# A change to a kernel

A Trainium2 kernel in raw Bass. Each change is traced through the code before it is run; then its result is given, and at the end why.

## The inputs

The reference program's inputs, by name, type and shape:

~~~text
x: float32 [1250, 512]
src: int32 [41250]
dst: int32 [41250]
edge_attr_512: float32 [41250, 512]
L0_gnn_virt_h: float32 [1, 512]
L0_gnn_virt_edge_index: int32 [2, 1]
L0_gnn_Wq: float32 [512, 512]
L0_gnn_Wk: float32 [512, 512]
L0_gnn_Wv: float32 [512, 512]
L0_gnn_bn_gamma: float32 [512]
L0_gnn_bn_beta: float32 [512]
L0_mix_w_qkv: float32 [512, 1536]
L0_mix_w_out: float32 [512, 512]
L0_mix_b_out: float32 [512]
L0_ffn_gate_w: float32 [8, 512]
L0_ffn_w1: float32 [8, 512, 128]
L0_ffn_b1: float32 [8, 128]
L0_ffn_w2: float32 [8, 128, 512]
L0_ffn_b2: float32 [8, 512]
L0_ffn_sw1: float32 [512, 512]
L0_ffn_sb1: float32 [512]
L0_ffn_sw2: float32 [512, 512]
L0_ffn_sb2: float32 [512]
L1_gnn_Wm: float32 [512, 512]
L1_gnn_bm: float32 [512]
L1_gnn_Wu: float32 [512, 1024]
L1_gnn_bu: float32 [512]
L1_gnn_gamma: float32 [512]
L1_gnn_beta: float32 [512]
L1_mix_qkv_w: float32 [1536, 512]
L1_mix_qkv_b: float32 [1536]
L1_mix_out_w: float32 [512, 512]
L1_mix_out_b: float32 [512]
L1_mix_ln_gamma: float32 [512]
L1_mix_ln_beta: float32 [512]
L1_ffn_attn_w: float32 [512, 1]
L1_ffn_attn_b: float32 [1]
L1_ffn_gate_w: float32 [512, 8]
L1_ffn_gate_b: float32 [8]
L1_ffn_w1: float32 [8, 512, 256]
L1_ffn_b1: float32 [8, 256]
L1_ffn_w2: float32 [8, 256, 512]
L1_ffn_b2: float32 [8, 512]
~~~

## The kernel

This version passes the check below. Parts that the changes do not touch are left out, as marked.

~~~python
import concourse.bass as bass
from concourse import mybir
from contextlib import ExitStack
import numpy as np
F32 = mybir.dt.float32
F32R = mybir.dt.float32r
BF16 = mybir.dt.bfloat16
FP16 = mybir.dt.float16
I32 = mybir.dt.int32
U32 = mybir.dt.uint32
U16 = mybir.dt.uint16
ALU = mybir.AluOpType
ACT = mybir.ActivationFunctionType
AX = mybir.AxisListType
ds = bass.ds
N = 1250
D = 512
# ... lines 18 to 20 left out
P = 125
NT = N // P
NP = NT // 2
KT = D // 128
EC = 128
GC = 6
# ... lines 27 to 30 left out
EPS = 1e-5
class Kernel:
    def __init__(self, nc, ctx):
        self.nc, self.ctx = nc, ctx
        self.banks = ctx.enter_context(nc.psum_tensor("banks", [128, 8, 512], F32))
        self.sems = []
    def sem(self, name):
        self.sems.append(self.nc.alloc_semaphore(name=name))
        return self.sems[-1]
    def clear(self):
        self.nc.clear_and_free_semaphores(self.sems)
        self.nc.all_engine_barrier()
# ... lines 43 to 49 stand in the diff
        def sb(name, shape, dt):
            return ctx.enter_context(nc.sbuf_tensor(name, shape, dt))
        SW = 418
        idx_i = sb("idx_i", [128, 2, G * GC], I32)
# ... lines 54 to 71 left out
        ct = sb("ct", [128, 3 * SW], F32)
# ... lines 73 to 78 left out
        s_hi = [k.sem(f"s_hi{c}") for c in range(GC)]
        s_lo = [k.sem(f"s_lo{c}") for c in range(GC)]
        s_oh = [k.sem(f"s_oh{c}") for c in range(GC)]
        s_use = [k.sem(f"s_use{c}") for c in range(GC)]
# ... lines 83 to 88 stand in the diff
        block = ctx.enter_context(nc.Block())
        edge_h = edge_attr.rearrange("(c p) f -> c p f", p=EC)
        def visits(eng, t):
            v0 = eng.value_load(tab[0:1, 0, ds(t, 1)], min_val=0, max_val=NT * G)
            v1 = eng.value_load(tab[0:1, 1, ds(t, 1)], min_val=1, max_val=NT * G)
            return v0, v1
        @block.sync
        def _(sp):
            sp.dma_start(idx_i[:, 0, :], src).then_inc(s_idx, 16)
            sp.dma_start(idx_i[:, 1, :], dst).then_inc(s_idx, 16)
            sp.wait_ge(s_tab, 1)
            with sp.Fori(0, NT) as t:
                v0, v1 = visits(sp, t)
                shift = sp.value_load(tab[0:1, 2, ds(t, 1)], min_val=0, max_val=2 * NT * G)
# ... lines 103 to 109 left out
        def _(pool):
# ... lines 111 to 129 left out
            with pool.Fori(0, NT) as t:
                v0, v1 = visits(pool, t)
                with pool.Fori(v0, v1) as v:
                    for c in POOL_LO:
                        pool.wait_ge(s_hi[c], v + 1)
                        pool.wait_ge(s_use[c], v + 1)
                        pool.tensor_tensor(e_lo[:, c, :], raw[:, c, :], e_hi[:, c, :].bitcast(F32),
# ... lines 137 to 142 stand in the diff
            with act.Fori(0, NT) as t:
                v0, v1 = visits(act, t)
                with act.Fori(v0, v1) as v:
                    for c in range(GC):
                        act.wait_ge(s_raw[c], v * 16 + 16)
                        act.wait_ge(s_use[c], v + 1)
# ... lines 149 to 154 stand in the diff
                               banks[:P, 4:6, 0:4 * P])
                act.copy(counts[:, ds(t, 1), 8:NT, :].rearrange("p t a f -> p (t a f)"),
                               banks[:P, 6, 0:2 * P]).then_inc(s_tre, 1)
        @block.vector
        def _(dve):
# ... lines 160 to 164 left out
            dg = dst_f[:, :].rearrange("p (g c) -> p g c", c=GC)
            dve.tensor_reduce(gext[:, 0, :], dg, AX.X, ALU.max).then_inc(s_prep, 1)
            dve.tensor_reduce(gext[:, 1, :], dg, AX.X, ALU.min, negate=True).then_inc(s_prep, 1)
            dve.wait_ge(s_all, 1)
            dve.wait_ge(s_iota, 1)
            step = [5]
            def link(ins):
                step[0] += 1
                ins.then_inc(s_prep, 1)
                dve.wait_ge(s_prep, step[0])
# ... lines 175 to 200 left out
            with dve.Fori(0, NT) as t:
                v0, v1 = visits(dve, t)
                shift = dve.value_load(tab[0:1, 2, ds(t, 1)], min_val=0, max_val=2 * NT * G)
                with dve.Fori(v0, v1) as v:
                    g = dve.snap(nc.s_assert_within(v + shift - NT * G, 0, G - 1))
                    for c in range(GC):
                        chunk = ds(g * GC + c, 1)
                        dve.wait_ge(s_use[c], v + 1)
                        dve.tensor_scalar(oh_s[:, c, :], iota_s[:, :], src_f[:, chunk], None, ALU.is_equal)
                        tile_nodes = iota_t[:, ds(t, 1), :].rearrange("p a f -> p (a f)")
                        dve.tensor_scalar(oh_d[:, c, :], tile_nodes, dst_f[:, chunk], None, ALU.is_equal)
                        dve.tensor_scalar(oh_db[:, c, :], tile_nodes, dst_f[:, chunk], None,
                                          ALU.is_equal).then_inc(s_oh[c], 1)
                        if c not in POOL_LO:
                            dve.wait_ge(s_hi[c], v + 1)
# ... lines 216 to 221 stand in the diff
            for c in range(GC):
                pe.sem_inc(s_use[c], 1)
            pe.sem_inc(s_tr, 1)
            pe.wait_ge(s_tab, 1)
            with pe.Fori(0, NT) as t:
                v0, v1 = visits(pe, t)
                pe.wait_ge(s_ct, t + 1)
# ... lines 229 to 232 left out
                with pe.Fori(v0, v1) as v:
# ... lines 234 to 245 left out
                pe.matmul(banks[:P, 3, :], zero_b[:, 0:P], zero_b[:, :], start=False, stop=True).then_inc(s_fin, 1)
                pe.wait_ge(s_ct, t + 2)
# ... lines 248 to 252 left out
class Weights:
    def __init__(self, k, sb, name, pieces, stages=2):
        self.pieces, self.stages = [], stages
# ... lines 256 to 259 left out
        self.stage = sb(f"{name}_stage", [128, stages, STAGE], F32)
        self.s_in = [k.sem(f"s_{name}_w_in{b}") for b in range(stages)]
        self.s_hi = k.sem(f"s_{name}_w_hi")
        self.s_lo = k.sem(f"s_{name}_w_lo")
    def view(self, n):
        hi = self.pieces[n][1]
        rows, size = hi.shape[0], hi.free_size()
        flat = self.stage[:rows, n % self.stages, 0:size]
        return flat if len(hi.shape) == 2 else flat.rearrange("p (a b) -> p a b", b=hi.shape[-1])
    def load(self, sp, *chosen):
        for n, ((dram, r, rows), _, _) in enumerate(self.pieces):
            if n >= self.stages:
                sp.wait_ge(self.s_lo, n - self.stages + 1)
            if callable(dram):
                dram = dram(*chosen)
            if rows:
                dram = dram[:, r:r + rows]
            sp.dma_start(self.view(n), dram).then_inc(self.s_in[n % self.stages], 16)
    def high(self, act):
        for n, (_, hi, _) in enumerate(self.pieces):
            act.wait_ge(self.s_in[n % self.stages], 16 * (n // self.stages + 1))
            act.copy(hi, self.view(n)).then_inc(self.s_hi, 1)
    def low(self, dve):
        for n, (_, hi, lo) in enumerate(self.pieces):
            dve.wait_ge(self.s_hi, n + 1)
            dve.tensor_tensor(lo, self.view(n), hi.bitcast(F32), ALU.subtract).then_inc(self.s_lo, 1)
    def split(self, pool):
        for n, (_, hi, lo) in enumerate(self.pieces):
            pool.wait_ge(self.s_in[n % self.stages], 16 * (n // self.stages + 1))
            pool.tensor_copy(hi, self.view(n)).then_inc(self.s_hi, 1)
            pool.wait_ge(self.s_hi, n + 1)
            pool.tensor_tensor(lo, self.view(n), hi.bitcast(F32), ALU.subtract).then_inc(self.s_lo, 1)
    def wait(self, pe, pieces=None):
        pe.wait_ge(self.s_lo, pieces or len(self.pieces))
def product(pe, out, lhs, rhs, at, terms, first=True, last=True):
# ... lines 295 to 301 left out
class Normed:
    def __init__(self, k, sb, name, x, mean, rstd, ident, bank, affine=None):
        self.k, self.x, self.mean, self.rstd, self.ident, self.bank = k, x, mean, rstd, ident, bank
# ... lines 305 to 316 left out
    def rows(self, dve, i):
        pair = i % NP if isinstance(i, int) else dve.snap(self.k.nc.s_assert_within(i % NP, 0, NP - 1))
        for h in range(2):
# ... lines 320 to 323 left out
            if self.affine:
                gamma, beta = self.affine
# ... lines 326 to 331 left out
    def transposes(self, pe, i):
        for h in range(2):
            pe.wait_ge(self.s_xn, 2 * i + h + 1)
            for c in range(KT):
                ins = pe.transpose(self.k.banks[:, self.bank + h, c * P:(c + 1) * P],
                                   self.xn[:, h, c * 128:(c + 1) * 128], self.ident[:P, :P])
            ins.then_inc(self.s_xt, 1)
# ... lines 339 to 345 left out
    def low(self, dve, i):
        for h in range(2):
            dve.wait_ge(self.s_xt, 2 * i + h + 1)
            dve.wait_ge(self.s_hi, 2 * i + h + 1)
            dve.tensor_tensor(self.lo[:, :, h, :], self.psum(h), self.hi[:, :, h, :].bitcast(F32),
                              ALU.subtract).then_inc(self.s_lo, 1)
    def wait(self, pe, i):
        pe.wait_ge(self.s_lo, 2 * i + 2)
# ... lines 354 to 357 left out
def chain(eng, sem, start=0):
    n = [start]
    def link(ins):
        n[0] += 1
        ins.then_inc(sem, 1)
        eng.wait_ge(sem, n[0])
    return link
def statistics(k, name, x, mean, rstd, again=None):
    nc = k.nc
    with ExitStack() as ctx:
        stats = ctx.enter_context(nc.sbuf_tensor(f"{name}_stats", [P, NT, nc.vector.BN_STATS_DIM], F32))
        mv = ctx.enter_context(nc.sbuf_tensor(f"{name}_mv", [P, NT, 2], F32))
        var = ctx.enter_context(nc.sbuf_tensor(f"{name}_var", [P, 2, NT], F32))
        s_bn = k.sem(f"s_{name}_bn")
        s_ag = k.sem(f"s_{name}_ag")
        s_st = k.sem(f"s_{name}_st")
        s_sq = k.sem(f"s_{name}_sq")
        block = ctx.enter_context(nc.Block())
# ... lines 376 to 397 left out
        def _(act):
            act.wait_ge(s_st, 2)
            act.activation(var[:, 1, :], var[:, 0, :], ACT.Sqrt).then_inc(s_sq, 1)
            if again is not None:
                act.wait_ge(s_st, 6)
                act.activation(var[:, 1, :], var[:, 0, :], ACT.Sqrt).then_inc(s_sq, 1)
def attention_phase(k, x, y, mean, rstd, counts, ident, Wq, Wk, Wv):
    nc = k.nc
    banks = k.banks
    with ExitStack() as ctx:
        def sb(name, shape, dt):
            return ctx.enter_context(nc.sbuf_tensor(name, shape, dt))
# ... lines 410 to 412 left out
        with ExitStack() as inner:
            def sbi(name, shape, dt):
                return inner.enter_context(nc.sbuf_tensor(name, shape, dt))
# ... lines 416 to 419 left out
            late = Weights(k, sbi, "aq", [(Wq.rearrange("(c p) f -> p c f", p=128), wq[0][:], wq[1][:])])
# ... lines 421 to 432 left out
            def _(sp):
                w.load(sp)
                late.load(sp)
            @block.gpsimd
            def _(pool):
                pool.memset(vs[:, :, :, DH:DH + 1], 1.0).then_inc(s_one, 1)
                late.split(pool)
# ... lines 440 to 502 left out
        on = sb("on", [P, 2, D // 2], F32)
        xt = Normed(k, sb, "att", x, mean, rstd, ident, 0)
# ... lines 505 to 517 left out
        block = ctx.enter_context(nc.Block())
        rows = ((0, 64), (64, 128))
# ... lines 520 to 683 left out
    nc, banks = k.nc, k.banks
    with ExitStack() as ctx:
        def sb(name, shape, dt):
            return ctx.enter_context(nc.sbuf_tensor(name, shape, dt))
        row = sb("bn_row", [P, 2, D], F32)
        sq = sb("bn_sq", [P, 2, D], F32)
        inv = sb("bn_inv", [P, 3, D], F32)
        s_row = k.sem("s_bnr")
# ... lines 692 to 694 left out
        s_u = k.sem("s_bnu")
# ... lines 696 to 699 left out
        block = ctx.enter_context(nc.Block())
# ... lines 701 to 703 left out
        def _(sp):
            sp.dma_start(row[:, 0, :], gamma.partition_broadcast(P)).then_inc(s_row, 16)
            sp.dma_start(row[:, 1, :], beta.partition_broadcast(P)).then_inc(s_row, 16)
# ... lines 707 to 717 left out
        def _(act):
            with act.Fori(0, NP) as i:
                for h in range(2):
                    act.wait_ge(s_d, 2 * i + h + 1)
                    act.wait_ge(s_u, 2 * i + h + 1)
                    act.activation(sq[:, h, :], tile(y, 2 * i + h), ACT.Square).then_inc(s_s, 1)
            act.wait_ge(s_c, 1)
            act.activation(inv[:, 1, :], inv[:, 0, :], ACT.Sqrt).then_inc(s_v, 1)
# ... lines 726 to 745 left out
        def _(pool):
            with pool.Fori(0, NP) as i:
                for h in range(2):
                    pool.wait_ge(s_o, 4 * i + 3 + h)
                    pool.tensor_tensor(tile(y, 2 * i + h), tile(y, 2 * i + h), tile(x, 2 * i + h),
                                       ALU.add).then_inc(s_p, 1)
def mix_phase(k, name, x, y, mean, rstd, ident, mask, head_cols, head_rows, wqkv, qkv_b, q_cols, wout, out_b, affine=None, base=None):
    nc, banks = k.nc, k.banks
    with ExitStack() as ctx:
        def sb(nm, shape, dt):
            return ctx.enter_context(nc.sbuf_tensor(f"{name}_{nm}", shape, dt))
        def sem(nm):
            return k.sem(f"s_{name}_{nm}")
# ... lines 759 to 763 left out
        rows = sb("rows", [P, 5, D], F32)
        s_row = sem("row")
        gb = (rows[:, 3, :], rows[:, 4, :]) if affine else None
        bias = qkv_b is not None
        with ExitStack() as inner:
            def sbi(nm, shape, dt):
                return inner.enter_context(nc.sbuf_tensor(nm, shape, dt))
# ... lines 771 to 814 left out
            def _(pool):
                pool.memset(ones[:, :], 1.0).then_inc(s_one, 1)
                late.split(pool)
# ... lines 818 to 853 left out
            def _(act):
                w.high(act)
                xt.high(act, 0)
                with act.Fori(0, NP) as i:
                    for h in range(2):
# ... lines 859 to 861 left out
                        else:
                            act.wait_ge(s_kp, 2 * i + h + 1)
                            src = banks[:P, 2 + h, :]
# ... lines 865 to 942 left out
        xt = Normed(k, sb, f"{name}q", x, mean, rstd, ident, 0, gb)
# ... lines 944 to 950 left out
        block = ctx.enter_context(nc.Block())
# ... lines 952 to 1066 left out
        def _(pool):
            pool.sem_inc(s_y, 2)
            with pool.Fori(0, NP) as i:
                for h in range(2):
                    t = 2 * i + h
                    if once is not None:
                        pool.wait_ge(s_b, t + 1)
                    pool.wait_ge(s_t, t + 3)
                    pool.tensor_tensor(tile(y, t), tile(y, t), tmp[:, h, :], ALU.add).then_inc(s_y, 1)
def eps_of(name):
    return {"mix0": 1e-6, "mix1": 1e-8}[name]
def flat(a, t):
    return a[:, ds(t, 1), :].rearrange("p a f -> p (a f)")
def plain(a, b, c):
    return a[:, c, :], b[:, c, :]
def experts_phase(k, x, mean, rstd, ident, sel, gate_w, w1, sw1, w2, sw2, b1_cols, b2_rows):
    nc, banks = k.nc, k.banks
    EX, FT = 8, 12
    with ExitStack() as ctx:
        def sb(nm, shape, dt):
            return ctx.enter_context(nc.sbuf_tensor(f"moe_{nm}", shape, dt))
        def sem(nm):
            return k.sem(f"s_moe_{nm}")
# ... lines 1090 to 1101 left out
        late = Weights(k, sb, "moel", [
            (w2.rearrange("e p f -> p e f"), v2[0][:, 0:EX], v2[1][:, 0:EX]),
            (sw2.rearrange("(c p) f -> p c f", p=128), v2[0][:, EX:], v2[1][:, EX:])])
        xt = Normed(k, sb, "moex", x, mean, rstd, ident, 0)
# ... lines 1106 to 1117 left out
        s_ge = sem("ge")
        s_ct = sem("ct")
# ... lines 1120 to 1127 left out
        block = ctx.enter_context(nc.Block())
        LINKS = 22
        order = list(range(EX, FT)) + list(range(EX))
        @block.sync
        def _(sp):
            sp.dma_start(b1[:, :], b1_cols).then_inc(s_bl, 16)
            sp.dma_start(hp[0:EX, :, :].rearrange("p a b -> p (a b)"), sel[:, 0:4 * P]).then_inc(s_bl, 16)
            sp.dma_start(hr[0:EX, :, :].rearrange("p a b -> p (a b)"), sel[:, 4 * P:8 * P]).then_inc(s_bl, 16)
            sp.dma_start(g1[0:EX, 0:2, :, :].rearrange("p a b c -> p (a b c)")[:, 0:EX * 128 - 8 * P],
                         sel[:, 8 * P:EX * 128]).then_inc(s_bl, 16)
            w.load(sp)
            late.load(sp)
        @block.gpsimd
        def _(pool):
            pool.iota(iota8[:, :], [[1, EX]], base=0, channel_multiplier=0,
                      allow_small_or_imprecise_dtypes=True).then_inc(s_c0, 1)
            late.split(pool)
# ... lines 1145 to 1213 left out
        def _(dve):
# ... lines 1215 to 1228 left out
            with dve.Fori(0, NP) as i:
                xt.rows(dve, i + 1)
                n = [0]
                def link(ins):
                    n[0] += 1
                    ins.then_inc(s_gs, 1)
                    dve.wait_ge(s_gs, LINKS * i + n[0])
# ... lines 1236 to 1242 left out
                dve.wait_ge(s_ge, i + 1)
# ... lines 1244 to 1261 left out
                dve.wait_ge(s_ct, i + 1)
# ... lines 1263 to 1266 left out
                dve.tensor_tensor(ctl[0:EX, :, :], tr, cth[0:EX, :, :].bitcast(F32), ALU.subtract).then_inc(s_cc, 1)
                for q in range(FT + 1):
# ... lines 1269 to 1273 left out
                    if q:
                        m, f = q - 1, order[q - 1]
                        dve.wait_ge(s_hh, FT * i + m + 1)
                        dve.tensor_tensor(ht[1][:, f, :, :].rearrange("p h n -> p (h n)"),
                                          (hp if f < EX else hr)[:, m % 2, :],
                                          ht[0][:, f, :, :].bitcast(F32).rearrange("p h n -> p (h n)"),
                                          ALU.subtract).then_inc(s_hl, 1)
                xt.low(dve, i + 1)
                for h in range(2):
# ... lines 1283 to 1289 stand in the diff
            return ctx.enter_context(nc.sbuf_tensor(f"gn_{nm}", shape, dt))
        def sem(nm):
            return k.sem(f"s_gn_{nm}")
        wms = [sb(f"wm{a}", [128, KT, D], F32R) for a in range(2)]
# ... lines 1294 to 1361 stand in the diff
                    product(pe, out, wms, at, feature_tile(f), range(KT), last=False)
                    g = gt[:, :, :].rearrange("p h n -> p (h n)")
# ... lines 1364 to 1412 stand in the diff
                        dve.wait_ge(s_x1, t - 1)
                    dve.tensor_scalar(xf[:, t % 2, :], x[:, t, :], mean[:, t:t + 1], rstd[:, t:t + 1], ALU.subtract,
                                      ALU.mult).then_inc(s_xf, 1)
                if 1 <= t <= NT:
                    dve.wait_ge(s_xh, t)
# ... lines 1418 to 1500 stand in the diff
    with ExitStack() as ctx:
        def sb(nm, shape, dt):
            return ctx.enter_context(nc.sbuf_tensor(f"po_{nm}", shape, dt))
        def sem(nm):
            return k.sem(f"s_po_{nm}")
        chosen = sb("chosen", [1, TOP], I32)
        gcol = sb("gcol", [P, TOP], F32)
        ones = sb("ones", [P, 128], F32)
        with ExitStack() as inner:
            def sbi(nm, shape, dt):
                return inner.enter_context(nc.sbuf_tensor(f"po_{nm}", shape, dt))
# ... lines 1512 to 1515 left out
            xa = sbi("xa", [P, NT, D], F32)
# ... lines 1517 to 1526 left out
            s_in, s_c, s_x, s_m, s_w, s_s = sem("in"), sem("c"), sem("x"), sem("m"), sem("w"), sem("s")
            s_all, s_e, s_pl, s_gl, s_ge, s_gb = sem("all"), sem("e"), sem("pl"), sem("gl"), sem("ge"), sem("gb")
            block = inner.enter_context(nc.Block())
            @block.sync
            def _(sp):
                sp.dma_start(aw[:, :], attn_w.partition_broadcast(P)).then_inc(s_in, 16)
                sp.dma_start(ab[:, :], attn_b.partition_broadcast(P)).then_inc(s_in, 16)
                sp.dma_start(gw[:, :, :], gate_w.rearrange("(c p) e -> p c e", p=128)).then_inc(s_in, 16)
                sp.dma_start(gb[:, :], gate_b.partition_broadcast(1)).then_inc(s_in, 16)
            @block.gpsimd
            def _(pool):
                pool.memset(ones[:, :], 1.0)
                pool.iota(iota8[:, :], [[1, EX]], base=0, channel_multiplier=0,
                          allow_small_or_imprecise_dtypes=True).then_inc(s_c, 1)
                pool.wait_ge(s_s, 4)
                pool.partition_all_reduce(glob[:, :], top[:, 0:1], 128, bass.bass_isa.ReduceOp.max).then_inc(s_all, 1)
            @block.vector
            def _(dve):
                dve.wait_ge(s_in, 64)
                for t in range(NT + 2):
# ... lines 1547 to 1549 left out
                    if t >= 2:
                        dve.wait_ge(s_m, t - 1)
                        dve.tensor_reduce(sc[:, 0, t - 2:t - 1], xw[:, t % 2, :], AX.X, ALU.add).then_inc(s_w, 1)
                    if 1 <= t <= NT:
# ... lines 1554 to 1556 left out
                        dve.tensor_tensor(xw[:, (t - 1) % 2, :], xa[:, t - 1, :], aw[:, :], ALU.mult).then_inc(s_m, 1)
# ... lines 1558 to 1596 left out
            def _(act):
                act.wait_ge(s_s, 5)
                act.activation(sc[:, 1, :], sc[:, 0, :], ACT.Exp, bias=top[:P, 1:2]).then_inc(s_e, 1)
                act.wait_ge(s_s, 10)
                act.activation(r1[:, 2], r1[:, 1], ACT.Exp).then_inc(s_ge, 1)
# ... lines 1602 to 1636 left out
        late = Weights(k, sb, "pol", pieces)
        xt = Normed(k, sb, "pox", x, mean, rstd, ident, 0)
# ... lines 1639 to 1648 left out
        block = ctx.enter_context(nc.Block())
        @block.sync
        def _(sp):
            e = [sp.value_load(chosen[0:1, j:j + 1], min_val=0, max_val=EX - 1) for j in range(TOP)]
            for j in range(TOP):
                sp.dma_start(b1[:, j * HT:(j + 1) * HT], b1_cols[ds(e[j], 1)].rearrange("a p f -> (a p) f"))\
                  .then_inc(s_b1, 16)
            w.load(sp, e)
            late.load(sp, e)
        @block.gpsimd
        def _(pool):
            late.split(pool)
# ... lines 1661 to 1686 left out
        def _(act):
# ... lines 1688 to 1691 left out
            with act.Fori(0, NP) as i:
                for f in range(FT):
# ... lines 1694 to 1698 left out
                    act.copy(ht[0][:, f, :, :].rearrange("p h n -> p (h n)"), hf[:, f % 2, :]).then_inc(s_hh, 1)
                xt.high(act, i + 1)
                for n in range(2 * TOP):
                    act.wait_ge(s_o, 2 * TOP * i + n + 1)
                    act.wait_ge(s_y, 2 * TOP * i + n + 1)
                    act.activation(eo[:, n % 2, :], banks[:P, 4 + n % 2, :], ACT.Gelu).then_inc(s_g, 1)
        @block.vector
        def _(dve):
# ... lines 1707 to 1712 left out
            with dve.Fori(0, NP) as i:
                xt.rows(dve, i + 1)
                for f in range(FT):
                    dve.wait_ge(s_hh, FT * i + f + 1)
                    dve.tensor_tensor(ht[1][:, f, :, :].rearrange("p h n -> p (h n)"), hf[:, f % 2, :],
                                      ht[0][:, f, :, :].bitcast(F32).rearrange("p h n -> p (h n)"),
                                      ALU.subtract).then_inc(s_hl, 1)
                xt.low(dve, i + 1)
                for n in range(2 * TOP):
# ... lines 1722 to 1726 left out
                    dve.scalar_tensor_tensor(flat(x, t), eo[:, n % 2, :], gcol[:, j:j + 1], flat(x, t), ALU.mult,
                                             ALU.add).then_inc(s_y, 1)
def graph_transformer(nc, x_in, src, dst, edge_attr, ident_in, mask_in, head_cols, head_rows, sel_in, mean_in,
                      wq, wk, wv, bn_gamma, bn_beta, mix0_wqkv, mix0_wout, mix0_bout,
                      f0_gate, f0_w1, f0_sw1, f0_w2, f0_sw2, f0_b1, f0_b2,
                      gn_wm, gn_wu, gn_bias, gn_gamma, gn_beta,
                      mix1_wqkv, mix1_b, mix1_bq, mix1_wout, mix1_bout, mix1_gamma, mix1_beta,
                      f1_attn_w, f1_attn_b, f1_gate_w, f1_gate_b, f1_w1, f1_b1, f1_w2, f1_b2, out):
    counts_d = nc.dram_tensor("edge_counts", [NT, P, NT, P], U16).ap()
    esum_d = nc.dram_tensor("edge_sums", [NT, P, D], F32).ap()
    with ExitStack() as ctx:
        k = Kernel(nc, ctx)
        ident = k.keep("ident", [128, 128], F32)
        mask = k.keep("mask", [128, 128], F32)
        ones_n = k.keep("ones_n", [128, 128], F32)
# ... lines 1742 to 1747 stand in the diff
        with ExitStack() as outer:
            counts = outer.enter_context(nc.sbuf_tensor("counts", [P, NT, NT, P], U16))
            with ExitStack() as inner:
                esum = inner.enter_context(nc.sbuf_tensor("esum", [P, NT, D], F32))
                with nc.Block() as block:
                    @block.sync
                    def _(sp):
                        sp.dma_start(ident[:, :], ident_in).then_inc(s_const, 16)
# ... lines 1756 to 1762 stand in the diff
                        for t in range(NT):
                            sp.dma_start(counts_d[t], counts[:, t, :, :]).then_inc(s_store, 16)
                            sp.dma_start(esum_d[t], esum[:, t, :]).then_inc(s_store, 16)
                        sp.wait_ge(s_store, 2 * NT * 16)
        with ExitStack() as rows:
            x = rows.enter_context(nc.sbuf_tensor("rows_x", [P, NT, D], F32))
            y = rows.enter_context(nc.sbuf_tensor("rows_y", [P, NT, D], F32))
            with ExitStack() as inner:
                counts = inner.enter_context(nc.sbuf_tensor("counts_back", [P, NT, NT, P], U16))
                with nc.Block() as block:
                    @block.sync
                    def _(sp):
                        for t in range(NT):
                            sp.dma_start(x[:, t, :], x_in[t * P:(t + 1) * P, :]).then_inc(s_x, 16)
                            sp.dma_start(counts[:, t, :, :], counts_d[t]).then_inc(s_x, 16)
                        sp.wait_ge(s_x, 2 * NT * 16)
                statistics(k, "st0", x, mean, rstd)
                attention_phase(k, x, y, mean, rstd, counts, ident, wq, wk, wv)
            batchnorm_phase(k, x, y, ones_n, bn_gamma, bn_beta)
            k.clear()
            mix_phase(k, "mix0", x, y, mean, rstd, ident, mask, head_cols, head_rows, mix0_wqkv, None, None, mix0_wout, mix0_bout)
            x, y = y, x
            statistics(k, "st1", x, mean, rstd)
            experts_phase(k, x, mean, rstd, ident, sel_in, f0_gate, f0_w1, f0_sw1, f0_w2, f0_sw2, f0_b1, f0_b2)
            k.clear()
# ... lines 1788 to 1794 stand in the diff
            with nc.Block() as block:
                @block.sync
                def _(sp):
                    for t in range(NT):
                        sp.dma_start(out[t * P:(t + 1) * P, :], y[:, t, :]).then_inc(s_out, 16)
                    sp.wait_ge(s_out, NT * 16)
# ... lines 1801 to 1850 left out
~~~

## The check

Each version is built for the chip and then run in the instruction-level simulator with its race detector on. The run must end, and the outputs must be finite and agree with the reference within bounds. A version can fail by a data race, a semaphore race, a deadlock, NaN or inf, wrong values, a read of memory that it has not written, or a refusal by the build. The simulator fills memory that was never written with NaN and refuses most reads of bytes that still belong to an earlier tile.

## Change 1, to the kernel above

~~~diff
--- before.py
+++ after.py
@@ -43,7 +43,7 @@
         self.sems = []
     def keep(self, name, shape, dt):
         return self.ctx.enter_context(self.nc.sbuf_tensor(name, shape, dt))
-def edge_phase(k, src, dst, edge_attr, counts, esum, ident):
+def edge_phase(k, src, dst, edge_attr, counts, esum, deg, ident):
     nc = k.nc
     ctx = ExitStack()
     with ctx:
@@ -83,6 +83,7 @@
         s_fin = k.sem("s_fin")
         s_ct = k.sem("s_ct")
         s_es = k.sem("s_es")
+        s_deg = k.sem("s_deg")
         s_tr = k.sem("s_tr")
         s_tre = k.sem("s_tre")
         banks = k.banks
@@ -137,6 +138,7 @@
                                            ALU.subtract).then_inc(s_lo[c], 1)
         @block.scalar
         def _(act):
+            act.sem_inc(s_deg, 1)
             act.sem_inc(s_ct, 1)
             act.sem_inc(s_tre, 1)
             act.wait_ge(s_tab, 1)
@@ -149,6 +151,7 @@
                         act.copy(e_hi[:, c, :], raw[:, c, :]).then_inc(s_hi[c], 1)
                 act.wait_ge(s_fin, t + 1)
                 act.wait_ge(s_tr, t + 1)
+                act.wait_ge(s_deg, t + 1)
                 act.copy(ct[:P, :].rearrange("p (b f) -> p b f", b=3), banks[:P, 0:3, 0:SW]).then_inc(s_ct, 1)
                 act.wait_ge(s_tr, t + 2)
                 act.copy(counts[:, ds(t, 1), 0:8, :].rearrange("p t (b a) f -> p (t b) (a f)", b=2),
@@ -216,6 +219,8 @@
                             dve.tensor_tensor(e_lo[:, c, :], raw[:, c, :], e_hi[:, c, :].bitcast(F32),
                                               ALU.subtract).then_inc(s_lo[c], 1)
                 dve.wait_ge(s_fin, t + 1)
+                dve.wait_ge(s_ct, t + 2)
+                dve.tensor_reduce(deg[:, ds(t, 1)], ct[:P, :], AX.X, ALU.add).then_inc(s_deg, 1)
                 dve.tensor_copy(esum[:, ds(t, 1), :].rearrange("p a f -> p (a f)"), banks[:P, 3, :]).then_inc(s_es, 1)
         @block.tensor
         def _(pe):
@@ -1283,7 +1288,7 @@
                     dve.wait_ge(s_o, 2 * i + h + 2)
                     dve.tensor_tensor(flat(x, 2 * i + h), flat(x, 2 * i + h), banks[:P, 6 + h, :],
                                       ALU.add).then_inc(s_y, 1)
-def graph_phase(k, x, y, mean, rstd, ident, counts_d, esum_d, wm, wu, bias_rows, gamma, beta):
+def graph_phase(k, x, y, mean, rstd, ident, deg, counts_d, esum_d, wm, wu, bias_rows, gamma, beta):
     nc, banks = k.nc, k.banks
     with ExitStack() as ctx:
         def sb(nm, shape, dt):
@@ -1294,68 +1299,100 @@
         wus = [sb(f"wu{a}", [128, 2 * KT, D], F32R) for a in range(2)]
         wbs = [sb(f"wb{a}", [2, 2, D], F32R) for a in range(2)]
         w = Weights(k, sb, "gn", [(wm.rearrange("(c p) f -> p c f", p=128), wms[0][:], wms[1][:]),
-                                  (wu.rearrange("(c p) f -> p c f", p=128), wus[0][:], wus[1][:]),
                                   (bias_rows, wbs[0][:], wbs[1][:])])
+        late = Weights(k, sb, "gnl", [(wu.rearrange("(c p) f -> p c f", p=128), wus[0][:], wus[1][:])], stages=1)
         xa = [sb(f"xa{a}", [P, NT, D], F32R) for a in range(2)]
         xf = sb("xf", [P, 2, D], F32)
-        ones = sb("ones", [P, 2], F32R)
+        row = late.stage[:P, 0, :].rearrange("p (a f) -> p a f", a=2)
         cin = sb("cin", [P, NT, P], U16)
         ein = sb("ein", [P, D], F32)
         cs = [sb(f"cs{a}", [P, NT, P], F32R) for a in range(2)]
-        dg = sb("dg", [P, 4], F32)
-        ag = sb("ag", [P, D + 2], F32)
+        rd = sb("rd", [P, 3, NT], F32)
+        ag = sb("ag", [P, 2, D + 2], F32)
         at = [sb(f"at{a}", [128, KT, 2, P], F32R) for a in range(2)]
         gt = sb("gt", [2, 2, P], F32R)
         mt = [sb(f"mt{a}", [128, KT, 2, P], F32R) for a in range(2)]
         xt = Normed(k, sb, "gnx", x, mean, rstd, ident, 0)
         og = sb("og", [P, 2, D], F32)
+        stats = sb("stats", [P, NT, nc.vector.BN_STATS_DIM], F32)
+        mv = sb("mv", [P, NT, 2], F32)
+        lr = sb("lr", [P, 3, NT], F32)
+        s_row = sem("row")
         s_xf, s_xh, s_x1 = sem("xf"), sem("xh"), sem("x1")
+        s_rd = sem("rd")
         s_in = [sem(f"in{a}") for a in range(2)]
         s_ch, s_cl = sem("ch"), sem("cl")
         s_ag = sem("ag")
-        s_dg = sem("dg")
+        s_e1 = sem("e1")
+        s_e2 = sem("e2")
         s_at = sem("at")
         s_ah, s_al = sem("ah"), sem("al")
-        s_mp, s_mh, s_ml = sem("mp"), sem("mh"), sem("ml")
-        s_u, s_ge, s_gx = sem("u"), sem("ge"), sem("gx")
+        s_mp = sem("mp")
+        s_mh, s_ml = sem("mh"), sem("ml")
+        s_u = sem("u")
+        s_ge = sem("ge")
+        s_gx, s_go = sem("gx"), sem("go")
+        s_bs, s_yb = sem("bs"), sem("yb")
+        s_ln, s_sq, s_f1, s_f2 = sem("ln"), sem("sq"), sem("f1"), sem("f2")
         block = ctx.enter_context(nc.Block())
-        LINKS = 6
+        def tile_of(eng, n):
+            return n % NT if isinstance(n, int) else eng.snap(nc.s_assert_within(n % NT, 0, NT - 1))
         @block.sync
         def _(sp):
+            def load(n):
+                t = tile_of(sp, n)
+                sp.wait_ge(s_cl, n + 1)
+                sp.dma_start(cin[:, :, :], counts_d[ds(t, 1), :, :, :].rearrange("t p a d -> (t p) a d")).then_inc(s_in[0], 16)
+                sp.wait_ge(s_e1, n + 1)
+                sp.dma_start(ein[:, :], esum_d[ds(t, 1), :, :].rearrange("t p f -> (t p) f")).then_inc(s_in[1], 16)
+            load(0)
             w.load(sp)
-            with sp.Fori(0, NT) as t:
-                sp.wait_ge(s_cl, t + 1)
-                sp.dma_start(cin[:, :, :], counts_d[ds(t, 1), :, :, :].rearrange("t p a d -> (t p) a d")).then_inc(s_in[0], 16)
-                sp.wait_ge(s_dg, LINKS * t + 1)
-                sp.dma_start(ein[:, :], esum_d[ds(t, 1), :, :].rearrange("t p f -> (t p) f")).then_inc(s_in[1], 16)
+            late.load(sp)
+            load(1)
+            load(2)
+            late.wait(sp)
+            sp.dma_start(row[:, 0, :], gamma.partition_broadcast(P)).then_inc(s_row, 16)
+            sp.dma_start(row[:, 1, :], beta.partition_broadcast(P)).then_inc(s_row, 16)
+            with sp.Fori(0, NP) as i:
+                load(2 * i + 3)
+                load(2 * i + 4)
+        @block.gpsimd
+        def _(pool):
+            late.split(pool)
+            pool.wait_ge(s_row, 32)
+            with pool.Fori(0, NT) as t:
+                pool.tensor_tensor(flat(y, t), flat(y, t), row[:, 1, :], ALU.add).then_inc(s_yb, 1)
         @block.tensor
         def _(pe):
+            def sums(n, h):
+                pe.wait_ge(s_cl, n + 2)
+                pe.wait_ge(s_e1, n + 1)
+                for c in range(NT):
+                    for m, (a, b) in enumerate(((0, 0), (0, 1), (1, 0))):
+                        ins = pe.matmul(banks[:P, 2 + h, :], cs[a][:, c, :], xa[b][:, c, :], start=c == 0 and m == 0,
+                                        stop=c == NT - 1 and m == 2)
+                ins.then_inc(s_ag, 1)
             pe.sem_inc(xt.s_used, 1)
             pe.sem_inc(s_ag, 1)
+            pe.sem_inc(s_at, 2)
+            pe.sem_inc(s_mp, 1)
+            pe.sem_inc(s_u, 1)
+            pe.wait_ge(s_x1, NT)
+            for n in range(2):
+                sums(n, n)
             xt.transposes(pe, 0)
-            pe.wait_ge(s_x1, NT + 1)
             w.wait(pe)
             with pe.Fori(0, NP) as i:
-                xt.wait(pe, i)
-                xt.transposes(pe, i + 1)
+                pe.wait_ge(s_ge, 2 * i + 1)
                 for h in range(2):
-                    pe.wait_ge(s_cl, 2 * i + h + 2)
-                    pe.wait_ge(s_dg, LINKS * (2 * i + h) + 1)
-                    for n in range(NT):
-                        for m, (a, b) in enumerate(((0, 0), (0, 1), (1, 0))):
-                            pe.matmul(banks[:P, 2, :], cs[a][:, n, :], xa[b][:, n, :], start=n == 0 and m == 0,
-                                      stop=n == NT - 1 and m == 2)
-                    for n in range(NT):
-                        for a in range(2):
-                            ins = pe.matmul(banks[:P, 3, 0:2], cs[a][:, n, :], ones[:, :], start=n == 0 and a == 0,
-                                            stop=n == NT - 1 and a == 1)
-                    ins.then_inc(s_ag, 1)
-                    pe.wait_ge(s_dg, LINKS * (2 * i + h + 1) + 1)
-                    pe.wait_ge(s_al, 2 * i + h + 1)
+                    pe.wait_ge(s_e2, 2 * i + h + 1)
                     for c in range(KT):
-                        pe.transpose(banks[:, 4, c * P:(c + 1) * P], ag[:, c * 128:(c + 1) * 128], ident[:P, :P])
-                    pe.transpose(banks[0:2, 5, 0:P], ag[:, D:D + 2], ident[:P, :P]).then_inc(s_at, 1)
-                pe.wait_ge(s_al, 2 * i + 3)
+                        pe.transpose(banks[:, 4 + h, c * P:(c + 1) * P], ag[:, h, c * 128:(c + 1) * 128], ident[:P, :P])
+                    if h == 0:
+                        pe.wait_ge(s_ml, i * KT + 2)
+                    pe.transpose(banks[0:2, 6 + h, 0:P], ag[:, h, D:D + 2], ident[:P, :P]).then_inc(s_at, 1)
+                sums(2 * i + 2, 0)
+                pe.wait_ge(s_al, 2 * i + 2)
                 for f in range(KT):
                     pe.wait_ge(s_ml, i * KT + f + 1)
                     out = banks[:, 6 + f % 2, 0:2 * P]
@@ -1364,49 +1401,74 @@
                     for a in range(2):
                         ins = pe.matmul(out, wbs[a][:, 0, f * 128:(f + 1) * 128], g, start=False, stop=a == 1)
                     ins.then_inc(s_mp, 1)
+                sums(2 * i + 3, 1)
+                xt.wait(pe, i)
+                xt.transposes(pe, i + 1)
+                late.wait(pe)
+                pe.wait_ge(s_ml, (i + 1) * KT + 2)
                 for h in range(2):
-                    if h == 0:
-                        pe.wait_ge(s_ml, (i + 1) * KT + 2)
-                    pe.wait_ge(s_ge, 2 * i + h + 1)
-                    out = banks[:P, 5, :]
+                    out = banks[:P, 4 + h, :]
                     product(pe, out, xt.parts(), wus, half_of(h), range(KT), last=False)
                     product(pe, out, mt, wus, lambda a, b, c: (a[:, c, h, :], b[:, KT + c, :]), range(KT), first=False,
                             last=False)
                     for a in range(2):
                         ins = pe.matmul(out, gt[:, h, :], wbs[a][:, 1, :], start=False, stop=a == 1)
                     ins.then_inc(s_u, 1)
-                pe.wait_ge(s_u, 2 * i + 2)
-                pe.wait_ge(s_ge, 2 * i + 3)
+                pe.wait_ge(s_u, 2 * i + 3)
                 pe.sem_inc(xt.s_used, 1)
         @block.scalar
         def _(act):
+            def counts_high(n):
+                act.wait_ge(s_in[0], n * 16 + 16)
+                act.wait_ge(s_ag, n + 1)
+                act.copy(cs[0][:, :, :], cin[:, :, :]).then_inc(s_ch, 1)
             act.sem_inc(s_ge, 1)
             for t in range(NT):
                 act.wait_ge(s_xf, t + 1)
                 act.copy(xa[0][:, t, :], xf[:, t % 2, :]).then_inc(s_xh, 1)
+            counts_high(0)
             w.high(act)
+            for n in (1, 2):
+                counts_high(n)
             xt.high(act, 0)
             with act.Fori(0, NP) as i:
+                act.wait_ge(s_mp, KT * i + 1)
+                act.wait_ge(s_u, 2 * i + 1)
                 for h in range(2):
-                    act.wait_ge(s_in[0], (2 * i + h) * 16 + 16)
-                    act.wait_ge(s_ag, 2 * i + h + 1)
-                    act.copy(cs[0][:, :, :], cin[:, :, :]).then_inc(s_ch, 1)
-                    act.wait_ge(s_at, 2 * i + h + 1)
-                    act.copy(at[0][:, :, h, :], banks[:, 4, 0:KT * P].rearrange("p (c n) -> p c n", n=P))
-                    act.copy(gt[:, h, :], banks[0:2, 5, 0:P]).then_inc(s_ah, 1)
+                    act.wait_ge(s_at, 2 * i + h + 3)
+                    act.copy(at[0][:, :, h, :], banks[:, 4 + h, 0:KT * P].rearrange("p (c n) -> p c n", n=P))
+                    act.copy(gt[:, h, :], banks[0:2, 6 + h, 0:P]).then_inc(s_ah, 1)
+                counts_high(2 * i + 3)
                 for f in range(KT):
-                    act.wait_ge(s_mp, KT * i + f + 1)
+                    act.wait_ge(s_mp, KT * i + f + 2)
                     act.copy(mt[0][:, f, :, :].rearrange("p h n -> p (h n)"), banks[:, 6 + f % 2, 0:2 * P]).then_inc(s_mh, 1)
+                counts_high(2 * i + 4)
                 for h in range(2):
-                    act.wait_ge(s_u, 2 * i + h + 1)
-                    act.activation(og[:, h, :], banks[:P, 5, :], ACT.Gelu).then_inc(s_ge, 1)
+                    act.wait_ge(s_u, 2 * i + h + 2)
+                    act.wait_ge(s_go, 2 * i + h + 1)
+                    act.activation(og[:, h, :], banks[:P, 4 + h, :], ACT.Gelu).then_inc(s_ge, 1)
                 xt.high(act, i + 1)
+            act.wait_ge(s_ln, 1)
+            act.activation(lr[:, 1, :], lr[:, 0, :], ACT.Sqrt).then_inc(s_sq, 1)
         @block.vector
         def _(dve):
+            def counts_low(n):
+                dve.wait_ge(s_ch, n + 1)
+                dve.tensor_tensor(cs[1][:, :, :], cin[:, :, :], cs[0][:, :, :].bitcast(F32),
+                                  ALU.subtract).then_inc(s_cl, 1)
+            def average(n, h):
+                t = tile_of(dve, n)
+                dve.wait_ge(s_in[1], n * 16 + 16)
+                dve.wait_ge(s_ag, n + 2)
+                dve.wait_ge(s_at, n + 1)
+                dve.tensor_tensor(ag[:, h, 0:D], banks[:P, 2 + h, :], ein[:, :], ALU.add).then_inc(s_e1, 1)
+                dve.tensor_copy(ag[:, h, D:D + 1], rd[:, 2, ds(t, 1)])
+                dve.wait_ge(s_e1, n + 2)
+                dve.tensor_scalar(ag[:, h, 0:D], ag[:, h, 0:D], rd[:, 1, ds(t, 1)], None, ALU.mult).then_inc(s_e2, 1)
             dve.sem_inc(s_cl, 1)
-            dve.sem_inc(s_al, 1)
+            dve.sem_inc(s_e1, 1)
             dve.sem_inc(s_ml, 2)
-            dve.sem_inc(s_dg, 1)
+            dve.sem_inc(s_go, 2)
             for t in range(NT + 1):
                 if t < NT:
                     if t >= 2:
@@ -1418,83 +1480,70 @@
                     dve.wait_ge(s_xf, t)
                     dve.tensor_tensor(xa[1][:, t - 1, :], xf[:, (t - 1) % 2, :], xa[0][:, t - 1, :].bitcast(F32),
                                       ALU.subtract).then_inc(s_x1, 1)
-            dve.memset(ones[:, :].bitcast(F32), 1.0).then_inc(s_x1, 1)
-            dve.wait_ge(s_x1, NT + 1)
-            dve.sem_inc(s_gx, 1)
-            dve.memset(ag[:, D + 1:D + 2], 1.0)
+            counts_low(0)
+            link = chain(dve, s_rd)
+            link(dve.tensor_scalar(rd[:, 0, :], deg[:, :], 1.0, None, ALU.max))
+            link(dve.reciprocal(rd[:, 1, :], rd[:, 0, :]))
+            link(dve.tensor_tensor(rd[:, 2, :], deg[:, :], rd[:, 1, :], ALU.mult))
+            dve.memset(ag[:, :, D + 1:D + 2], 1.0)
+            dve.wait_ge(s_x1, NT)
+            w.low(dve)
+            counts_low(1)
+            average(0, 0)
             xt.rows(dve, 0)
-            w.low(dve)
+            counts_low(2)
+            average(1, 1)
             xt.low(dve, 0)
             with dve.Fori(0, NP) as i:
-                xt.rows(dve, i + 1)
+                for h in range(2):
+                    dve.wait_ge(s_ah, 2 * i + h + 1)
+                    dve.tensor_tensor(at[1][:, :, h, :], banks[:, 4 + h, 0:KT * P].rearrange("p (c n) -> p c n", n=P),
+                                      at[0][:, :, h, :].bitcast(F32), ALU.subtract).then_inc(s_al, 1)
                 for h in range(2):
                     t = 2 * i + h
-                    dve.wait_ge(s_ch, t + 1)
-                    dve.tensor_tensor(cs[1][:, :, :], cin[:, :, :], cs[0][:, :, :].bitcast(F32),
-                                      ALU.subtract).then_inc(s_cl, 1)
-                    n = [1]
-                    def link(ins):
-                        n[0] += 1
-                        ins.then_inc(s_dg, 1)
-                        dve.wait_ge(s_dg, LINKS * t + n[0])
-                    dve.wait_ge(s_ag, t + 2)
-                    dve.wait_ge(s_in[1], t * 16 + 16)
-                    link(dve.tensor_copy(dg[:, 0:2], banks[:P, 3, 0:2]))
-                    link(dve.tensor_scalar(dg[:, 2:3], dg[:, 0:1], 1.0, None, ALU.max))
-                    link(dve.reciprocal(dg[:, 3:4], dg[:, 2:3]))
-                    link(dve.tensor_tensor(ag[:, D:D + 1], dg[:, 0:1], dg[:, 3:4], ALU.mult))
-                    link(dve.tensor_tensor(ag[:, 0:D], banks[:P, 2, :], ein[:, :], ALU.add))
-                    link(dve.tensor_scalar(ag[:, 0:D], ag[:, 0:D], dg[:, 3:4], None, ALU.mult))
-                    assert n[0] == LINKS + 1
-                    dve.wait_ge(s_ah, t + 1)
-                    dve.tensor_tensor(at[1][:, :, h, :], banks[:, 4, 0:KT * P].rearrange("p (c n) -> p c n", n=P),
-                                      at[0][:, :, h, :].bitcast(F32), ALU.subtract).then_inc(s_al, 1)
+                    dve.wait_ge(s_go, t + 1)
+                    dve.tensor_scalar(xf[:, h, :], flat(x, t), mean[:, ds(t, 1)], rstd[:, ds(t, 1)], ALU.subtract,
+                                      ALU.mult).then_inc(s_gx, 1)
+                xt.rows(dve, i + 1)
+                counts_low(2 * i + 3)
+                average(2 * i + 2, 0)
                 for f in range(KT):
                     dve.wait_ge(s_mh, KT * i + f + 1)
                     dve.tensor_tensor(mt[1][:, f, :, :].rearrange("p h n -> p (h n)"), banks[:, 6 + f % 2, 0:2 * P],
                                       mt[0][:, f, :, :].bitcast(F32).rearrange("p h n -> p (h n)"),
                                       ALU.subtract).then_inc(s_ml, 1)
+                counts_low(2 * i + 4)
+                average(2 * i + 3, 1)
                 for h in range(2):
                     t = 2 * i + h
-                    dve.wait_ge(s_gx, 4 * i + 1)
-                    dve.tensor_scalar(xf[:, h, :], flat(x, t), mean[:, ds(t, 1)], rstd[:, ds(t, 1)], ALU.subtract,
-                                      ALU.mult).then_inc(s_gx, 1)
+                    dve.wait_ge(s_gx, t + 1)
+                    dve.wait_ge(s_ge, t + 2)
+                    dve.tensor_tensor(flat(x, t), xf[:, h, :], og[:, h, :], ALU.add).then_inc(s_go, 1)
+                xt.low(dve, i + 1)
                 for h in range(2):
                     t = 2 * i + h
-                    dve.wait_ge(s_gx, 4 * i + 3 + h)
-                    dve.wait_ge(s_ge, t + 2)
-                    dve.tensor_tensor(flat(x, t), xf[:, h, :], og[:, h, :], ALU.add).then_inc(s_gx, 1)
-                xt.low(dve, i + 1)
-    with ExitStack() as ctx:
-        row = ctx.enter_context(nc.sbuf_tensor("gn_row", [P, 2, D], F32))
-        s_row = k.sem("s_gn_row")
-        s_fin = k.sem("s_gn_fin")
-        m2 = ctx.enter_context(nc.sbuf_tensor("gn_m2", [P, NT], F32))
-        r2 = ctx.enter_context(nc.sbuf_tensor("gn_r2", [P, NT], F32))
-        statistics(k, "gn2", x, m2, r2)
-        block = ctx.enter_context(nc.Block())
-        @block.sync
-        def _(sp):
-            sp.dma_start(row[:, 0, :], gamma.partition_broadcast(P)).then_inc(s_row, 16)
-            sp.dma_start(row[:, 1, :], beta.partition_broadcast(P)).then_inc(s_row, 16)
-        @block.vector
-        def _(dve):
+                    dve.wait_ge(s_go, t + 3)
+                    dve.bn_stats(flat(stats, t), flat(x, t)).then_inc(s_bs, 1)
+            dve.wait_ge(s_bs, NT)
+            for t in range(NT):
+                dve.bn_aggr(mv[:, t, :], stats[:, t, :]).then_inc(s_bs, 1)
+            dve.wait_ge(s_bs, 2 * NT)
+            dve.tensor_scalar(lr[:, 0, :], mv[:, :, 1], EPS, None, ALU.add).then_inc(s_ln, 1)
+            dve.wait_ge(s_sq, 1)
+            dve.reciprocal(lr[:, 2, :], lr[:, 1, :]).then_inc(s_ln, 1)
+            dve.wait_ge(s_ln, 2)
             dve.wait_ge(s_row, 32)
+            dve.wait_ge(s_yb, NT)
             with dve.Fori(0, NP) as i:
-                for step in range(4):
-                    for h in range(2):
-                        t = 2 * i + h
-                        if step:
-                            dve.wait_ge(s_fin, 8 * i + 2 * step - 1 + h)
-                        if step == 0:
-                            ins = dve.tensor_scalar(flat(x, t), flat(x, t), m2[:, ds(t, 1)], r2[:, ds(t, 1)],
-                                                    ALU.subtract, ALU.mult)
-                        elif step < 3:
-                            ins = dve.tensor_tensor(flat(x, t), flat(x, t), row[:, step - 1, :],
-                                                    (ALU.mult, ALU.add)[step - 1])
-                        else:
-                            ins = dve.tensor_tensor(flat(y, t), flat(y, t), flat(x, t), ALU.add)
-                        ins.then_inc(s_fin, 1)
+                for h in range(2):
+                    t = 2 * i + h
+                    dve.scalar_tensor_tensor(flat(x, t), flat(x, t), mv[:, ds(t, 1), 0], row[:, 0, :], ALU.subtract,
+                                             ALU.mult).then_inc(s_f1, 1)
+                for h in range(2):
+                    t = 2 * i + h
+                    dve.wait_ge(s_f1, t + 1)
+                    dve.scalar_tensor_tensor(flat(y, t), flat(x, t), lr[:, 2, ds(t, 1)], flat(y, t), ALU.mult,
+                                             ALU.add).then_inc(s_f2, 1)
 def pooled_phase(k, x, mean, rstd, ident, attn_w, attn_b, gate_w, gate_b, w1, b1_cols, w2, b2):
     nc, banks = k.nc, k.banks
     EX, HT, TOP = 8, 2, 2
@@ -1742,6 +1791,7 @@
         mean = k.keep("mean", [P, NT], F32)
         rstd = k.keep("rstd", [P, NT], F32)
         again = k.keep("again", [P, NT], F32)
+        deg = k.keep("deg", [P, NT], F32)
         s_const = k.sem("s_const")
         s_x = k.sem("s_x")
         s_store = k.sem("s_store")
@@ -1756,7 +1806,7 @@
                         sp.dma_start(mask[:, :], mask_in).then_inc(s_const, 16)
                         sp.dma_start(ones_n[:, :], mean_in).then_inc(s_const, 16)
                         sp.wait_ge(s_const, 48)
-                edge_phase(k, src, dst, edge_attr, counts, esum, ident)
+                edge_phase(k, src, dst, edge_attr, counts, esum, deg, ident)
                 with nc.Block() as block:
                     @block.sync
                     def _(sp):
@@ -1788,7 +1838,7 @@
             statistics(k, "st2", x, mean, rstd, again)
             mix_phase(k, "mix1", x, y, mean, again, ident, mask, head_cols, head_rows, mix1_wqkv, mix1_b, mix1_bq, mix1_wout, mix1_bout,
                       affine=(mix1_gamma, mix1_beta), base=(mean, rstd))
-            graph_phase(k, x, y, mean, rstd, ident, counts_d, esum_d, gn_wm, gn_wu, gn_bias, gn_gamma, gn_beta)
+            graph_phase(k, x, y, mean, rstd, ident, deg, counts_d, esum_d, gn_wm, gn_wu, gn_bias, gn_gamma, gn_beta)
             statistics(k, "st3", y, mean, rstd)
             pooled_phase(k, y, mean, rstd, ident, f1_attn_w, f1_attn_b, f1_gate_w, f1_gate_b, f1_w1, f1_b1, f1_w2, f1_b2)
             s_out = k.sem("s_out")
~~~

### Trace

Step 1. Hunks in order.
- `edge_phase` gains `deg` and semaphore `s_deg`. ACT pre-increments it and waits on it before writing `ct`; DVE waits `s_ct`, reduces `ct[:P, :]` into `deg[:, t]`, and increments it.
- `graph_phase`: `wu` moves to `late` (stages=1, split on Pool). `row` is a view of `late.stage`. `ones`, `dg` and `s_dg` go. `rd`, two-slot `ag`, `stats`, `mv`, `lr` and new semaphores arrive.
- SP loads run ahead, n = 0..12. Pool adds beta to `y`.
- PE: `sums` in banks 2/3, transposes in 4/5 and 6/7, products in 6/7, updates in 4/5.
- ACT and DVE are reordered to match. The closing layer norm is fused into the block.
- The caller keeps `deg` [P, NT] and passes it on.

Step 2. Edge degree. ACT at t=0 waits `s_deg` 1 (its own increment), copies `ct`, and `s_ct` becomes 2. DVE waits t+2 = 2, reduces, and `s_deg` becomes 2. ACT at t=1 waits 2 before overwriting `ct`; at t=9 it waits 10, met by the reduce of t=8. Two engines increment `s_deg`, but DVE's first increment follows ACT's copy through `s_ct`, which follows ACT's wait for 1, so no wait has two possible sources.

Step 3. Is it the same degree? The old sum contracted `cs`, source on partitions, giving one value per destination. `ct` has destinations on partitions and 3*418 = 1254 source columns. The last four are beyond N = 1250; the matmul lines are left out, but `is_equal` with a source index below 1250 leaves them zero. All 1254 columns are written by the copy. Output and input are F32 in SBUF, legal on VectorE. `deg` is kept, so it outlives the edge phase.

Step 4. `row = late.stage[:P, 0, :].rearrange(..., a=2)` needs STAGE = 1024 for rows of 512. The definition is left out. `Weights` cuts pieces by `(dram, r, rows)`, which suggests a fixed chunk, and a stage of 4096 would not match gamma's shape. No printed line contradicts 1024, though none proves it.

Step 5. Reuse of that stage. SP does `late.wait(sp)`, so every Pool subtract has completed before gamma and beta land. Pool and DVE both wait `s_row` 32, the full count of both DMAs. Closed.

Step 6. Space, in bytes per partition, with STAGE 1024. Kept 1696, x and y 40960: 42656. Weights 16384+32768+8192 = 57344; stages 8192+4096; `xa` 40960; `xf` 4096; `cin` 2500; `ein` 2048; `cs` 10000; `rd` 120; `ag` 4112; `at` 8000; `gt` 1000; `mt` 8000; Normed about 12096; `og` 4096; `stats`, `mv`, `lr` 440. The phase takes about 167004 (57344+12288+40960+4096+2500+2048+10000+120+4112+8000+1000+8000+12096+4096+440 = 167100, which corrects the first figure). Total 209756 against about 208 KiB. The Trainium skill's SBUF page gives that usable size. About 3 KB remains for padding.

Step 7. Prologue by hand. Pre-increments: `s_cl` 1, `s_e1` 1, `s_ag` 1, `s_at` 2, `s_ml` 2, `s_go` 2, `s_ge` 1, `s_mp` 1, `s_u` 1.
- `load(0)` passes both waits. ACT `counts_high(0)`, DVE `counts_low(0)`: `s_cl` 2.
- PE `sums(0,0)` waits `s_cl` 2 and `s_e1` 1: `s_ag` 2.
- The third piece of `w` needs `w.s_lo` 1 from `w.low`, which DVE reaches without needing `load(1)`.
- `load(1)` takes `cin` at `s_cl` 2; `counts_high(1)` needs `s_ag` 2; `counts_low(1)` gives `s_cl` 3.
- `average(0,0)`: `s_e1` 2. `sums(1,1)` needs 3 and 2: `s_ag` 3. `load(2)` `cin` at 3; `counts_low(2)` gives 4; `average(1,1)` gives `s_e1` 3.
- `xt.low(0)` needs transposes(0), issued after `sums(1,1)`, and `xt.high(0)`, after `counts_high(2)`. No cycle.

Step 8. Iteration i=0. PE transposes on `s_e2` 1 and 2 give `s_at` 3, 4. `sums(2,0)` needs `s_cl` 4, `s_e1` 3: `s_ag` 4. ACT copies `at`, `gt`; DVE brings `s_al` to 2. `counts_high(3)` needs `s_ag` 4. `load(3)` `cin` needs `s_cl` 4; `counts_low(3)` gives 5; `average(2,0)` needs `s_at` 3 and gives `s_e1` 4. Products proceed; `s_ml` reaches 6. `sums(3,1)` needs 5 and 4: `s_ag` 5. `counts_low(4)` and `average(3,1)` follow. Updates need `s_ml` 6; gelu needs `s_u` 2, 3 and `s_go` 1, 2; the add needs `s_ge` 2, 3; `xt.high(1)` follows gelu, `xt.low(1)` follows that. For i=2 the numbers shift by 4 and 8; at i=4 `average(11,1)` gives `s_e1` 13, which passes `load(12)`. No hang.

Step 9. Banks. Bank 4+h is written by the updates after `s_al` 2i+2, which implies ACT and DVE have read it; the next transposes wait `s_ge` 2i+1. Banks 6/7 take `gt` transposes after `s_ml` 4i+2; product f=0 follows `s_al`, which follows `s_ah`, so ACT's `gt` read is over. f=2 waits `s_ml` 4i+3, the read of f=0. Bank 2+h is rewritten two sums later, after `s_e1`. Banks 0/1 are rewritten after `xt.wait(pe, i)`. No collision.

Step 10. SBUF overwrites. `cs` is rewritten only after `s_ag` of the previous sums. `ag[:, h]` is rewritten at `s_at` n+1, met by transposes of n-2. `at` waits `s_mp` 4i+1; `gt` and `mt` wait `s_u` 2i+1. `og` waits `s_go`. The copy into `ag[:, h, D:D+1]` has no increment; PE relies on the later `s_e2` of the same engine, whose queue the PSUM page calls strict FIFO.

Step 11. Does every load get a reader? `load(12)`'s `ein` is waited by nobody: `average` ends at 11. The DMA may outlive the block. `ein` lies about 117 KB into the phase's area; `statistics` is small, and the printed pooled buffers look shorter than that, though their lines are partly left out. Only an overlap there would turn this into a race.

Step 12. Ending. `bn_stats` waits `s_go` t+3, the add of t. `bn_aggr` waits `s_bs` 10. Sqrt waits `s_ln` 1; the reciprocal waits `s_sq`. Then (x − mean)·gamma, `s_f1`, and x·rstd + y with beta already in y after `s_yb` 10. This equals the old order up to rounding. Scalars are [P, 1] F32.

Step 13. Weighing. No certain fault appears. The residual doubts are STAGE, the slim space margin and the unwaited last `ein` load. The riskiest new access is the gamma/beta DMA into `late.stage`, closed by `late.wait(sp)`. The forecast is that the version passes.

Verdict before the run: it passes the check (chance of passing: 77 in 100).

### Result

The version failed with a semaphore race.

~~~text
SemaphoreRace: The program ends on core 0 but no engine of the core is ordered after these semaphore increments. Wait for each on core 0 before the program ends (a plain Pool drain also waits for Pool's own DMAs):
  semaphore $179 s_gn_in1: SP (I-6144) (incremented it to 208)
~~~

## Trying a fix

Step 11 found it: semaphore $179, `s_gn_in1`, stands at 208 = 13 * 16 because of `load(12)`, while the last wait on `s_in[1]`, in `average(11, 1)`, is for 192. A wait for 208 must be supplied; SP issues the load, so its queue suits. `s_in[0]` already has its 208 wait.

~~~diff
--- before.py
+++ after.py
@@ -1357,4 +1357,5 @@
                 load(2 * i + 3)
                 load(2 * i + 4)
+            sp.wait_ge(s_in[1], (NT + 3) * 16)
         @block.gpsimd
         def _(pool):
~~~

After its loop SP waits for (10 + 3) * 16 = 208, which all thirteen loads of `ein` together reach, so the last transfer ends inside the block and before its memory is given back. `load(12)` needs `s_e1` 13 and `average(11, 1)` gives it, so the wait cannot hang. No space is added. The remaining risk is a second fault behind this one, such as wrong values, which the traced counts make unlikely. Chance of passing: 88 in 100.

The patched version passed the check.

The run confirms that a wait for 208 on `s_in[1]` ends the report and that no other fault hid behind it; the patched version was not run on a chip. The patch cures the fault and adds no order beyond the missing one. It keeps the surplus loads of n = 10 to 12. "A wait for 208 must be supplied" is too strong: leaving out the `ein` load of n = 12 would also remove the uncovered increment, though no run tried that.

## Why change 1 failed

The deciding rule comes from the message: some engine must be ordered after each DMA increment before the program ends, whether or not anything reads the data. In the passing kernel SP loaded `NT` tiles and DVE waited on `s_in[1]` up to 160, the last count.

Chip harm is unclear: nothing reads the extra load, but the Trainium skill's DMA page says that only the full increment shows that data has landed, and `ein` lies in memory released after the phase.

The trace in hindsight. Step 11 reached the exact place: "`load(12)`'s `ein` is waited by nobody: `average` ends at 11." It then assumed "Only an overlap there would turn this into a race", so it asked only whether later phases reuse the bytes. The check as printed also fails a version for a semaphore race, which needs no overlap. Setting thirteen increments of 16 beside DVE's last wait showed that before the run.

Step 8 counted `s_e1` to 13 correctly, but only to show that `load(12)` is issued; "No hang" did not ask who waits for its result. Step 13 then listed the load as a residual doubt and still found "No certain fault".

To carry over. Compare each DMA semaphore's final count with the largest value any engine waits for, above all when a change makes loads run ahead of their readers. Even when nobody reads a load's data, some engine must be ordered after its increments before the program ends. A wait for the full count does this, and by the message a plain Pool drain does it for Pool's own DMAs.
